# A change to a kernel

A Trainium2 kernel in Tile. Each change is traced through the code before it is run; then its result is given, and at the end why.

## The inputs

From the reference program:

~~~python
kernel_name = 'mk_perceiver_d4_seqx_r4_16a352'
~~~

The reference program's inputs, by name, type and shape:

~~~text
x: float32 [2, 64, 256]
ctx_768: float32 [2, 1024, 192]
mask_BxS2_bk0: bool [2, 1024]
L0_xattn_ln_x_g: float32 [192]
L0_xattn_ln_x_b: float32 [192]
L0_xattn_ln_l_g: float32 [256]
L0_xattn_ln_l_b: float32 [256]
L0_xattn_qn_g: float32 [64]
L0_xattn_kn_g: float32 [64]
L0_xattn_Wq: float32 [256, 256]
L0_xattn_Wkv: float32 [512, 192]
L0_xattn_Wlkv: float32 [512, 256]
L0_xattn_Wo: float32 [256, 256]
L0_xattn_bo: float32 [256]
L0_attn_Wq: float32 [256, 512]
L0_attn_Wkv: float32 [256, 128]
L0_attn_Wo: float32 [512, 256]
L0_attn_norm_w: float32 [256]
L0_attn_norm_b: float32 [256]
L0_attn_out_norm_w: float32 [256]
L0_attn_out_norm_b: float32 [256]
L0_ffn_router_w: float32 [8, 256]
L0_ffn_w1: float32 [8, 256, 512]
L0_ffn_w2: float32 [8, 512, 256]
L1_xattn_Wq: float32 [256, 256]
L1_xattn_bq: float32 [256]
L1_xattn_Wk: float32 [192, 256]
L1_xattn_bk: float32 [256]
L1_xattn_Wv: float32 [192, 256]
L1_xattn_bv: float32 [256]
L1_xattn_Wo: float32 [256, 256]
L1_xattn_bo: float32 [256]
L1_attn_W: float32 [32, 256]
L1_attn_b: float32 [32]
L1_ffn_gate_w: float32 [256, 8]
L1_ffn_w1: float32 [8, 256, 1024]
L1_ffn_b1: float32 [8, 1024]
L1_ffn_w2: float32 [8, 1024, 256]
L1_ffn_b2: float32 [8, 256]
L2_xattn_w_q: float32 [256, 1024]
L2_xattn_w_k: float32 [192, 1024]
L2_xattn_w_v: float32 [192, 1024]
L2_xattn_w_o: float32 [1024, 256]
L2_xattn_b_o: float32 [256]
L2_attn_qkv_w: float32 [256, 768]
L2_attn_qkv_b: float32 [768]
L2_attn_qn_scale: float32 [16]
L2_attn_qn_bias: float32 [16]
L2_attn_kn_scale: float32 [16]
L2_attn_kn_bias: float32 [16]
L2_attn_ttt_gate: float32 [256, 1024]
L2_attn_ttt_val: float32 [256, 1024]
L2_attn_ttt_proj: float32 [1024, 256]
L2_attn_proj_w: float32 [256, 256]
L2_attn_proj_b: float32 [256]
L2_ffn_router_w: float32 [8, 256]
L2_ffn_w_gate: float32 [8, 512, 256]
L2_ffn_w_up: float32 [8, 512, 256]
L2_ffn_w_down: float32 [8, 256, 512]
L3_xattn_Wq: float32 [256, 256]
L3_xattn_bq: float32 [256]
L3_xattn_Wk: float32 [192, 256]
L3_xattn_bk: float32 [256]
L3_xattn_Wv: float32 [192, 256]
L3_xattn_bv: float32 [256]
L3_xattn_W1: float32 [256, 512]
L3_xattn_b1: float32 [512]
L3_xattn_W2: float32 [512, 256]
L3_xattn_b2: float32 [256]
L3_attn_Wz: float32 [256, 256]
L3_attn_bz: float32 [256]
L3_attn_Wh: float32 [256, 256]
L3_attn_bh: float32 [256]
L3_ffn_Wg: float32 [256, 8]
L3_ffn_bg: float32 [8]
L3_ffn_W0: float32 [8, 256, 1024]
L3_ffn_b0: float32 [8, 1024]
L3_ffn_W1: float32 [8, 256, 1024]
L3_ffn_b1: float32 [8, 1024]
L3_ffn_W2: float32 [8, 1024, 256]
L3_ffn_b2: float32 [8, 256]
~~~

## The kernel

This version passes the check below. Parts that the changes do not touch are left out, as marked.

~~~python
from contextlib import ExitStack, contextmanager
import concourse.bass as bass
import concourse.tile as tile
from concourse import mybir
from concourse.masks import make_identity
from concourse._compat import with_exitstack
F32 = mybir.dt.float32
U8 = mybir.dt.uint8
BF16 = mybir.dt.bfloat16
U32 = mybir.dt.uint32
AF = mybir.ActivationFunctionType
ALU = mybir.AluOpType
# ... lines 13 to 35 left out
_SMALL = [("l0f", 8), ("l1f", 8), ("l2f", 8), ("l3f", 8), ("l1a", 32)]
def _places(columns):
    at, places = 0, {}
# ... lines 39 to 43 left out
COL, N_COL = _places(_COL)
SMALL, N_SMALL = _places(_SMALL)
@with_exitstack
def tile_perceiver(ctx: ExitStack, tc: tile.TileContext, i: dict, out: bass.AP):
    nc = tc.nc
    const = ctx.enter_context(tc.tile_pool(name="const", bufs=1))
    xpool = ctx.enter_context(tc.tile_pool(name="x", bufs=2))
    tok = ctx.enter_context(tc.tile_pool(name="tok", bufs=2))
    small = ctx.enter_context(tc.tile_pool(name="small", bufs=4))
    wpool = ctx.enter_context(tc.tile_pool(name="w", bufs=1))
    def stage_pool(**given):
        return tc.tile_pool(reuse_waits="tile", **given)
    psum_now = {"split": None, "scope": ctx.enter_context(ExitStack())}
    @contextmanager
    def psum(pairs, singles):
        if psum_now["split"] != (pairs, singles):
            scope = psum_now["scope"]
            scope.close()
            psum_now.update(
                split=(pairs, singles),
                a=scope.enter_context(stage_pool(name="ps_a", bufs=pairs, space=PSUM)),
                b=scope.enter_context(stage_pool(name="ps_b", bufs=singles, space=PSUM)),
            )
        yield
    def bank():
        return psum_now["b"].tile([P, 512], F32, tag="b", name="bank")
# ... lines 70 to 80 left out
    def evacuate_affine(dst, src, scale, bias):
        turn[0] ^= 1
        if turn[0]:
            nc.vector.tensor_scalar(dst, src, scale, bias, ALU.mult, ALU.add)
        else:
            nc.scalar.activation(dst, src, AF.Identity, bias=bias, scale=scale)
    def evacuate_bias(dst, src, bias):
# ... lines 88 to 90 left out
        else:
            nc.scalar.activation(dst, src, AF.Identity, bias=bias, scale=1.0)
    W_BUFS = {"w8": 6, "w4": 4, "w2": 6}
    def weight(name, index=None):
        src = i[name] if index is None else i[name][index]
# ... lines 96 to 98 left out
        tag = "w2" if size <= 2048 else "w4" if size <= 4096 else "w8"
# ... lines 100 to 115 left out
        at, n = ROW[name]
        return rows[:, at : at + n]
    def col(name, k=0):
        at, _ = COL[name]
        return cols[:, at + k : at + k + 1]
    def router(name, c):
        at, n = SMALL[name]
# ... lines 123 to 133 left out
    nc.gpsimd.affine_select(
        out=heads, in_=heads, pattern=[[-16, 8]], compare_op=ALU.is_ge, fill=0.0, base=0,
        channel_multiplier=1,
    )
    nc.gpsimd.affine_select(
        out=heads, in_=heads, pattern=[[16, 8]], compare_op=ALU.is_ge, fill=0.0, base=15,
# ... lines 140 to 149 left out
    place = const.tile([P, 1], F32, name="place")
    nc.gpsimd.iota(
        place, pattern=[[0, 1]], base=0, channel_multiplier=1,
# ... lines 153 to 156 left out
    for k in range(6, -1, -1):
        bit = bits[:, k : k + 1]
        nc.vector.tensor_scalar(bit, place, float(1 << k), None, ALU.is_ge)
        nc.vector.scalar_tensor_tensor(place, bit, -float(1 << k), place, ALU.mult, ALU.add)
# ... lines 161 to 174 left out
    def table_for(func, behind):
        nc.scalar.activation(junk, behind, func, scale=0.0)
    def rstd_of(var, n=1, then=None, bias=eps, scale=1.0):
        root, r = stat(n, "root"), stat(n, "rstd")
        nc.scalar.activation(root, var, AF.Sqrt, bias=bias, scale=scale)
# ... lines 180 to 199 left out
        for at in range(0, n, 4):
# ... lines 201 to 213 left out
    def residual(x, ps, bias=None):
# ... lines 215 to 222 left out
    def in_written_order(behind=None):
        traced = nc.cur_bb.bb.instructions
        first = len(traced)
        last = {}
        for ins in reversed(traced):
            if ins.engine == ET.PE:
                last[ET.PE] = ins
                break
        yield last
        def put_behind(ins, other):
            tc.add_manual_dep(
                ins, other.name,
                mybir.DependencyInfo(
                    mybir.DependencyClass.NoSync, mybir.DependencyReason.DATA
                ),
                reason="in_written_order",
            )
        for ins in nc.cur_bb.bb.instructions[first:]:
            if ins.engine in (ET.PE, ET.DVE, ET.Activation, ET.Pool):
                if ins.engine in last:
                    put_behind(ins, last[ins.engine])
                elif behind and ins.engine == ET.PE:
                    for other in behind.values():
                        if other.engine != ET.Pool:
                            put_behind(ins, other)
                last[ins.engine] = ins
    def keep_busy(n, ps=None):
        if ps is None:
            ps = bank()
        for _ in range(n):
            nc.tensor.matmul(ps[:, :D], ones, ctxA[:, 0, 0, :D], start=True, stop=True)
    waiting = []
# ... lines 255 to 259 left out
    def gate(xT, name, bias=None):
        ps = bank()
# ... lines 262 to 271 left out
        nc.scalar.activation(th, diff, AF.Tanh, scale=0.5)
        at = small.tile([P, 8], U32, tag="at", name="at")
# ... lines 274 to 284 left out
        ps = bank()
# ... lines 286 to 288 left out
        ps = bank()
        nc.tensor.matmul(ps[:, :D], cT, b2, start=True, stop=True)
        return residual(x, ps[:, :D])
    class Mix:
        def __init__(self, x, comb):
            self.x, self.comb = x, comb
# ... lines 295 to 303 left out
        ps = bank()
# ... lines 305 to 311 left out
    def context_values(ps, w, b, t, us=(0, 1)):
# ... lines 313 to 321 left out
    class NarrowKeys:
        def __init__(self, v_pool, bk):
            self.kT = {}
            self.v = v_pool.tile([P, NB, 2, 4, D], F32, name="n_v")
            self.bk = bk
        def room(self, pool, pieces):
            for c, b in pieces:
                self.kT[c, b] = pool.tile([P, 2, 512], F32, name=f"n_kT{c}{b}")
# ... lines 330 to 399 left out
    class NarrowKeysAhead(NarrowKeys):
        def evict_keys(self, dst, src, bias):
            nc.scalar.activation(dst, src, AF.Identity, bias=bias, scale=1.0)
        def evict_values(self, dst, src):
            nc.scalar.copy(dst, src)
    def steps(work, n=9):
        for _, _ in zip(range(n), work):
            pass
    PAIRS, OVER = 4, 4
    class Counting:
        def __init__(self, pool):
            def made(n, name):
                return pool.tile([P, n], F32, name=name)
            self.count = made(P, "count1")
            nc.gpsimd.iota(
                self.count, pattern=[[1, P]], base=1, channel_multiplier=0,
                allow_small_or_imprecise_dtypes=True,
            )
            self.upto = made(P, "upto")
            nc.gpsimd.affine_select(
                out=self.upto, in_=ones, pattern=[[1, P]], compare_op=ALU.is_ge, fill=0.0,
                base=0, channel_multiplier=-1,
            )
            p = made(1, "pcol")
            nc.gpsimd.iota(
                p, pattern=[[0, 1]], base=0, channel_multiplier=1,
                allow_small_or_imprecise_dtypes=True,
            )
            p32 = made(1, "pmod")
            for k, src in ((5, p), (6, p32)):
                nc.vector.scalar_tensor_tensor(
                    p32, bits[:, k : k + 1], -float(1 << k), src, ALU.mult, ALU.add
                )
            is_of = made(8, "is_of")
            nc.vector.tensor_scalar(is_of, iota8, p32, None, ALU.is_equal)
            self.first_of = is_of[:, :PAIRS]
            self.change = made(PAIRS, "change")
            nc.vector.tensor_tensor(
                self.change, is_of[:, PAIRS:], is_of[:, :PAIRS], ALU.subtract
            )
            self.p, self.p32 = p, p32
            self.less_sums = made(24, "less_sums")
        def router_sums(self):
# ... lines 443 to 449 stand in the diff
    class Shelf:
        def __init__(self, name, order, place, more=None):
            self.name, self.order, self.place, self.more = name, order, place, more
            self.at = {}
        def room(self, tag, n):
            if tag == "more":
                return self.more.tile([P, n], F32, name="more_w")
            return wpool.tile([P, n], F32, tag=tag, bufs=W_BUFS[tag], name=f"{self.name}_w_sb")
        def keep(self, key, t, wide):
            self.at[key] = lambda c, f: t[:, c * wide + f.start : c * wide + f.stop]
        def load(self, r):
            for n in self.order:
                src = i[f"{self.name}_w{n}"]
                _, _, chunks, wide = src.shape
                for j in range(2):
                    t = self.room(self.place(r, n), chunks * wide)
                    nc.sync.dma_start(t, src[r + PAIRS * j].rearrange("p c f -> p (c f)"))
                    self.keep((r, j, n), t, wide)
        def fetch(self, j, n, index, pool):
            src = i[f"{self.name}_w{n}"]
            _, _, chunks, wide = src.shape
            if pool is None:
                t = self.room("more", chunks * wide)
            else:
                t = pool.tile([P, chunks * wide], F32, name=f"m_w{n}")
            nc.gpsimd.indirect_dma_start(
                t, None, src.rearrange("e p c f -> (e p) (c f)"),
                bass.IndirectOffsetOnAxis(ap=index[:, j : j + 1], axis=0),
                bounds_check=8 * P - 1, oob_is_err=False,
            )
            self.keep((OVER, j, n), t, wide)
    def quarter_tile(j):
        return slice(j * 32, j * 32 + 32), j
    class Level:
        def __init__(self, name, act, width, gated, least, biases=None, b2=None, bias=None):
            self.name, self.act, self.width, self.gated = name, act, width, gated
            self.least, self.step = least, 64 - least
            self.biases, self.b2, self.bias = biases, b2, bias
        def room_for_sums(self):
            low, high = slice(0, 512), slice(512, 1024)
            ps = two_banks()
            if self.width == 512:
                return [[(ps[:, low], 1, low, 0), (ps[:, high], 1, high, 1)]]
            if not self.gated:
                return [[(ps[:, low], 1, low, 0), (ps[:, high], 1, high, 1)]]
            other = two_banks()
# ... lines 496 to 505 left out
    def experts(level, x, shelf, pool, over_pool, fill):
        count, width, name = consts.count, level.width, level.name
# ... lines 508 to 516 left out
        def hidden(r, half, tiles):
            for part, n, f, _ in half:
                for c in range(2):
                    for s, j in tiles:
                        nc.tensor.matmul(
                            part[s], xg[r][:, c, s], shelf.at[r, j, n](c, f),
# ... lines 523 to 525 left out
        def add_biases(r, halves):
            for half in halves:
                for part, _, _, k in half:
# ... lines 529 to 533 left out
        def gates(r, half, h):
            if r not in prods:
                prods[r] = pool.tile([P, width], F32, name="m_prod", bufs=2)
            if not level.gated:
                for k, (part, _, _, _) in enumerate(half):
# ... lines 539 to 568 left out
        def out_of(r, ps, tiles):
            last = width // P - 1
            for f in range(last + 1):
                for s, j in tiles:
                    nc.tensor.matmul(
                        ps[s, :D], hT[r][:, f, s], shelf.at[r, j, 2](f, slice(0, D)),
                        start=(f == 0), stop=(f == last),
# ... lines 576 to 580 left out
            if level.b2 is not None:
                nc.tensor.matmul(acc, cT, level.b2, start=True, stop=False, skip_group_check=True)
        def scatter(r):
            nc.tensor.matmul(
                acc, from_slot[:, r], y[r], start=(r == 0 and level.b2 is None),
                stop=(r >= PAIRS - 1), skip_group_check=True,
            )
        def read_split(r):
            split[r] = nc.values_load(
                split_at[0:1, r : r + 1], engines=[ET.PE], min_val=0, max_val=1,
                skip_runtime_bounds_check_because="a comparison wrote it",
            )
        def by_tiles(r, behind, work):
            with tc.If(split[r] == 1) as shared:
                with in_written_order(behind):
                    work(level.tiles_of(True))
            with shared.Else():
                with in_written_order(behind):
                    work(level.tiles_of(False))
        with in_written_order() as done:
# ... lines 601 to 613 stand in the diff
            accumulate(ps[:, :8], [(xT[:, c, :], router(name, c)) for c in range(2)])
            lg, best = stat(8, "logits"), stat(8, "best")
            nc.vector.scalar_tensor_tensor(
                lg, consts.less_sums_of(name), mv[:, 0:1], ps[:, :8], ALU.mult, ALU.add
            )
            if level.bias is None:
                nc.vector.tensor_scalar(lg, lg, r_, None, ALU.mult)
            else:
                nc.vector.scalar_tensor_tensor(lg, lg, r_, level.bias, ALU.mult, ALU.add)
            nc.vector.max(best, lg)
            at = small.tile([P, 8], U32, tag="at", name="at")
            nc.vector.max_index(at, best, lg)
            atf = stat(8, "atf")
            nc.vector.tensor_copy(atf, at)
            first, second, mask = (pool.tile([P, 8], F32, name=f"m_m{k}") for k in range(3))
            nc.vector.tensor_scalar(first, iota8, atf[:, 0:1], None, ALU.is_equal)
            nc.vector.scalar_tensor_tensor(
                mask, iota8, atf[:, 1:2], first, ALU.is_equal, ALU.add
            )
            away = pool.tile([P, 8], F32, name="m_away")
# ... lines 634 to 636 left out
            nc.scalar.activation(th, diff, AF.Tanh, scale=0.5)
            fill(1)
            ps = bank()
            nc.tensor.matmul(ps[:, 8:16], ones, mask, start=True, stop=True)
            nc.tensor.matmul(ps[:, :8], consts.upto, mask, start=True, stop=False)
            nc.tensor.matmul(ps[:, :8], ident, away, start=False, stop=True)
            fill(2)
# ... lines 644 to 676 left out
            def owned(r):
# ... lines 678 to 680 left out
                nc.vector.tensor_scalar(
                    own[r], count, limit[:, r : r + 1], consts.change[:, r : r + 1],
                    ALU.is_gt, ALU.mult,
                )
                nc.vector.tensor_scalar(
                    own[r], own[r], consts.first_of[:, r : r + 1], None, ALU.add
# ... lines 687 to 707 left out
            more = pool.tile([P, 8], F32, name="m_more")
            any_over = small.tile([P, 1], U32, tag="any", name="any_over")
            most = stat(name="g_most")
            nc.vector.tensor_tensor(more, number, limit, ALU.subtract)
            nc.vector.tensor_reduce(most, more, AX.X, ALU.max)
# ... lines 713 to 729 left out
        def over_features():
            mine, upto_e, off = (pool.tile([P, 8], F32, name=f"m_n{k}") for k in range(3))
            nc.vector.tensor_scalar(mine, more, 32.0, None, ALU.is_gt)
            nc.vector.scalar_tensor_tensor(mine, more, 0.0, mine, ALU.is_gt, ALU.add)
# ... lines 734 to 742 left out
            index = small.tile([P, 4], U32, tag="index", name="index")
            nc.vector.tensor_scalar(index, expert, float(P), consts.p, ALU.mult, ALU.add)
# ... lines 745 to 751 left out
            place = stat(2, "place_over")
            for k, m in enumerate((first, second)):
                nc.vector.scalar_tensor_tensor(
                    mine, m, 1.0, off, ALU.mult, ALU.mult, accum_out=place[:, k : k + 1]
                )
            over, over_w, one_w = (
                pool.tile([P, P], F32, name=n) for n in ("over", "over_w", "one_w")
            )
            nc.vector.tensor_scalar(over, count, place[:, 0:1], None, ALU.is_equal)
            nc.vector.tensor_scalar(over_w, over, w[:, 0:1], None, ALU.mult)
            nc.vector.tensor_scalar(
                one_w, count, place[:, 1:2], w[:, 1:2], ALU.is_equal, ALU.mult
            )
            nc.vector.scalar_tensor_tensor(
                over, count, place[:, 1:2], over, ALU.is_equal, ALU.add
            )
            nc.vector.tensor_tensor(over_w, over_w, one_w, ALU.add)
            gather(OVER, over)
# ... lines 770 to 773 left out
            if level.biases is not None:
                own[OVER] = pool.tile([P, P], F32, name="own_over")
                nc.vector.tensor_scalar(
                    own[OVER].rearrange("p (k s) -> p k s", k=4),
                    expert.unsqueeze(2).to_broadcast([P, 4, 32]), consts.p32, None, ALU.is_equal,
                )
                add_biases(OVER, sums)
            for j in range(4):
                for n in (1, 0) if level.gated and width == 1024 else (1,):
                    shelf.fetch(j, n, index, over_pool)
# ... lines 784 to 787 left out
            return index
        def over_outputs(index):
            for k in range(turns):
                turn(OVER, k)
            po = bank()
            for j in range(4):
                shelf.fetch(j, 2, index, over_pool)
                out_of(OVER, po, [quarter_tile(j)])
            take_y(OVER, po)
            scatter(OVER)
        seen = done
        for h, half in enumerate(sums):
            by_tiles(0, seen, lambda tiles: hidden(0, half, tiles))
            with in_written_order() as seen:
# ... lines 802 to 804 left out
                if half is sums[-1]:
                    ways_back()
                    gather(1)
                    for k in range(turns):
                        if k == turns - 1:
                            fill(3)
                        turn(0, k)
                    sums = open_sums(1)
        for r in range(1, PAIRS):
            for h, half in enumerate(sums):
                by_tiles(r, seen, lambda tiles: hidden(r, half, tiles))
                with in_written_order() as seen:
                    gates(r, half, h)
                    if r == 1 and h == 0:
                        start_sum()
                    if h == len(sums) - 1:
                        if r + 1 < PAIRS:
                            gather(r + 1)
                        po = bank()
            by_tiles(r - 1, seen, lambda tiles: out_of(r - 1, po, tiles))
            with in_written_order() as seen:
                take_y(r - 1, po)
                for k in range(turns):
# ... lines 828 to 853 stand in the diff
    with psum(2, 4), stage_pool(name="l0x", bufs=1) as pool, stage_pool(
        name="l0x_prep", bufs=2
    ) as prep, in_written_order():
        xh = pool.tile([P, NB, 2, 4, CD + 1], F32, name="xh")
        cx_dram = i["ctx"].rearrange("p (b n t) d -> p b n t d", b=NB, n=2)
        wv = pool.tile([CH + 1, 2, D], F32, name="l0x_wv")
        m8 = pool.tile([P, NB, NK], U8, name="m8")
        wk = weight("l0x_wk")
        wlkv = weight("l0x_wlkv")
        wq = weight("l0x_wq")
        for b in range(NB):
            nc.sync.dma_start(ctxA[:, b], i["ctxA"][:, b])
            nc.sync.dma_start(ctxB[:, b], i["ctxB"][:, b])
            for t in (0, 2):
                for n in range(2):
                    nc.sync.dma_start(
                        xh[:, b, n, t : t + 2, :CD], cx_dram[:, b, n, t : t + 2, :]
                    )
        nc.sync.dma_start(m8, i["mask"].partition_broadcast(P))
        nc.sync.dma_start(wv[:CH], i["l0x_wv"])
        wo = weight("l0x_wo")
# ... lines 875 to 971 left out
        def turn_keys(g):
            n = 2 if g == LAT else 4
            for c in range(2):
# ... lines 975 to 979 left out
                if g == LAT:
                    nc.scalar.activation(kTl[:, c, :], ps[:, :P], AF.Copy, scale=col("l0x_kg"))
                    for h in range(2):
                        r = half[h]
                        nc.scalar.activation(
                            qx[r, c, :, r],
                            ps[r, P : 2 * P].rearrange("p (b q) -> p b q", b=NB),
                            AF.Copy, scale=gq[r],
                        )
                else:
                    b, t = groups[g]
                    nc.scalar.activation(
                        kT[:, c, b, :, t : t + 2, :],
                        ps.rearrange("p (n t k) -> p n t k", n=2, t=2),
                        AF.Copy, scale=col("l0x_kg"),
# ... lines 995 to 1028 left out
        def softmax(k):
            main, extra = sc[k]
            b, _ = k
# ... lines 1032 to 1041 left out
            for n, keys in enumerate((slice(0, NK), slice(NK, NK + P))):
                nc.scalar.activation(
                    p[k][:, keys], p[k][:, keys], AF.Exp, bias=neg[:, 0:1], scale=-1.0,
# ... lines 1045 to 1055 left out
        def weigh(k):
            b, _ = k
            po = bank()
            accumulate(
                po[:, : CD + 1],
# ... lines 1061 to 1063 left out
            nc.vector.tensor_scalar(u[k], po[:, : CD + 1], rinv[k], None, ALU.mult)
# ... lines 1065 to 1086 left out
        for part in range(2):
# ... lines 1088 to 1091 left out
        ps = bank()
# ... lines 1093 to 1122 left out
        for g in range(4):
# ... lines 1124 to 1127 left out
            if g < 3:
                fill = kv1.values_apart(g // 2, 2 * (g % 2))
                steps(fill, 1)
# ... lines 1131 to 1148 left out
            if g < 3:
                steps(fill)
# ... lines 1151 to 1176 left out
        ps = bank()
# ... lines 1178 to 1180 left out
    kv1.room(ahead1.enter_context(stage_pool(name="l1x_k", bufs=1)), pieces)
    fill = [kv1.keys(0, 0), kv1.keys(0, 1), kv1.keys(1, 0), kv1.values(1, 2)]
    steps(fill[0], 3)
    with psum(2, 4), stage_pool(name="l0a", bufs=1) as pool, in_written_order():
# ... lines 1185 to 1189 left out
        steps(fill[1], 2)
        ps = bank()
# ... lines 1192 to 1197 left out
        ps = features(xlT, wkv, 0, 1)
# ... lines 1199 to 1201 left out
        for j in range(2):
            ps = features(xlT, wq, 2 * j, 2)
            dst = qT[j].rearrange("p c t -> p (c t)")
            if j == 0:
                nc.vector.tensor_scalar(dst, ps[:, :D], 0.125, None, ALU.mult)
                steps(fill[0])
            else:
                nc.scalar.activation(dst, ps[:, :D], AF.Identity, scale=0.125)
        own = [slice(b * S, (b + 1) * S) for b in range(NB)]
        ps = bank()
# ... lines 1212 to 1246 left out
        steps(fill[1])
        steps(fill[2], 2)
# ... lines 1249 to 1262 left out
        for g in range(2):
            po = [bank() for n in range(2)]
            for b in range(NB):
                for n in range(2):
                    nc.tensor.matmul(
                        po[n][own[n], :D].rearrange("p (m t) -> p m t", m=2)[:, :, own[b]],
                        v[own[n], own[b]], pT[g][own[n], :, own[b]], start=True, stop=True,
                    )
            nc.scalar.copy(oT[g][own[0]].rearrange("p m t -> p (m t)"), po[0][own[0], :D])
            nc.vector.tensor_copy(oT[g][own[1]].rearrange("p m t -> p (m t)"), po[1][own[1], :D])
        ps = bank()
# ... lines 1274 to 1277 left out
        steps(fill[2], 1)
        steps(fill[3], 1)
# ... lines 1280 to 1283 left out
        nc.scalar.activation(r, mv[:, 1:2], AF.Sqrt, bias=eps, scale=1.0)
        steps(fill[2])
# ... lines 1286 to 1293 left out
    with psum(2, 4), stage_pool(name="l0f", bufs=2) as pool:
        with in_written_order():
            xl = layernorm(x, then=AF.Gelu)
            steps(fill[3], 1)
            xlT = turned_rows(xl)
            steps(fill[3])
# ... lines 1300 to 1310 left out
    def narrow_attention(pool, att, x, wq, bq, bv, kv, gap, tail=()):
# ... lines 1312 to 1320 left out
        at = COL[bq][0]
# ... lines 1322 to 1328 left out
        sc, p, total, pT, part = {}, {}, {}, {}, {}
        def queries(ps, c):
            for n in range(2):
                for h in range(2):
# ... lines 1333 to 1337 left out
                    else:
                        nc.scalar.activation(
                            dst, src, AF.Identity, bias=bq_own[:, 4 * h + k : 4 * h + k + 1],
                            scale=one,
                        )
        def scores(r, busy=0):
            for u in (2 * r, 2 * r + 1):
                b, c, t = units[u]
                sc[u] = two_banks()
                if u % 2 == 0:
                    keep_busy(busy, sc[u])
# ... lines 1349 to 1363 left out
        def exponentials(u):
            if u % 4 == 0:
                total[u // 4] = stat(4, "total")
            nc.scalar.activation(
                p[u], p[u], AF.Exp, bias=sc[u], scale=-1.0,
# ... lines 1369 to 1376 left out
        def turn(u, k, busy=0):
# ... lines 1378 to 1383 left out
            keep_busy(busy, ps)
# ... lines 1385 to 1399 left out
        def spread(g):
            rinv = stat(4, "rinv")
            nc.vector.reciprocal(rinv, total[g])
            wide = att.tile([P, 4, 32], F32, tag="wide", bufs=2, name="wide")
            nc.gpsimd.tensor_copy(wide, rinv.unsqueeze(2).to_broadcast([P, 4, 32]))
            return wide
        def weigh_into(po, g, kcs):
            b, c, _ = units[4 * g]
            for kc in kcs:
                for t in range(4):
                    nc.tensor.matmul(
                        po[32 * t : 32 * t + 32, :P],
# ... lines 1412 to 1414 left out
        def weigh(g, k, wide=None):
            po = bank()
            weigh_into(po, g, range(4 * k, 4 * k + 4))
            if k == 0:
                nc.tensor.transpose(po[:, P : 2 * P], wide.rearrange("p t d -> p (t d)"), ident)
            return po
        def first_half(g, po):
            part[g] = att.tile([P, 2 * P], F32, tag="part", bufs=1, name="part")
            nc.vector.tensor_copy(part[g], po[:, : 2 * P])
            own = part[g][:, P:]
            nc.gpsimd.tensor_tensor(own, own, parity, ALU.mult)
        def second_half(g, po):
            nc.vector.tensor_tensor(part[g][:, :P], po[:, :P], part[g][:, :P], ALU.add)
        def heads_of(g, weighed=None):
            b, c, _ = units[4 * g]
# ... lines 1430 to 1437 left out
        with in_written_order():
            steps(gap, 3)
            xlT = turned_rows(layernorm(x, then=AF.Exp))
            steps(gap)
# ... lines 1442 to 1448 left out
            for r in range(rounds):
                g, k = r // 2 - 1, r % 2
                mine, other = 2 * r, 2 * r + 1
                more = r + 1 < rounds
                if g >= 0 and k == 0:
                    wide = spread(g)
                exponentials(other)
                if more:
# ... lines 1457 to 1459 left out
                if g >= 0:
                    po = weigh(g, k, wide)
                    (second_half if k else first_half)(g, po)
                if more:
                    exponentials(mine + 2)
                    largest(other + 2)
                else:
                    wide = spread(g + 1)
# ... lines 1468 to 1474 left out
            part[g] = att.tile([P, 2 * P], F32, tag="part", bufs=1, name="part")
            ps = two_banks()
            nc.tensor.transpose(ps[:, :P], wide.rearrange("p t d -> p (t d)"), ident)
            nc.vector.tensor_tensor(part[g][:, P:], ps[:, :P], parity, ALU.mult)
            po = two_banks()
            weigh_into(po, g, range(8))
            steps(tail, 1)
            heads_of(g, po)
            steps(tail)
        return oT
    ahead = ExitStack()
    kv3 = NarrowKeysAhead(
        ahead.enter_context(stage_pool(name="l3x_v", bufs=1, side="right")), "l3x_bk"
    )
    kv3.wv = weight("l3x_wv")
    fill = [kv3.values_of(0, 0), kv3.values_of(0, 1), kv3.values(0, 2), kv3.values(1, 0)]
    with psum(3, 2), stage_pool(name="l1x", bufs=1) as pool, stage_pool(
        name="l1x_att", bufs=3
    ) as att:
        wq, wo = weight("l1x_wq"), weight("l1x_wo")
        oT = narrow_attention(
            pool, att, x, wq, "l1x_bq", "l1x_bv", kv1, kv1.keys(1, 1), fill[0]
        )
        ps = bank()
        accumulate(ps[:, :D], [(oT[:, c, :], wo[:, c, :]) for c in range(2)])
        x = residual(x, ps[:, :D], row("l1x_bo"))
    ahead1.close()
    consts = Counting(ctx.enter_context(stage_pool(name="counting", bufs=1)))
    bias_scope = ExitStack()
    l1f_bs = bias_scope.enter_context(stage_pool(name="l1f_bs", bufs=1)).tile(
        [64, 512], F32, name="l1f_bs"
    )
    shelf = Shelf(
        "l1f", (1, 2), lambda r, n: "more" if (r, n) in ((1, 2), (2, 1)) else "w8",
        bias_scope.enter_context(stage_pool(name="l1f_more", bufs=4)),
    )
    with psum(2, 4), stage_pool(name="l1a", bufs=1) as pool, in_written_order():
        steps(fill[0], 1)
        steps(fill[1], 2)
        xl = layernorm(x, then=AF.Exp)
        steps(fill[0])
        xlT = turned_rows(xl)
        ps = bank()
# ... lines 1518 to 1524 stand in the diff
            nc.gpsimd.memset(t, 0.0)
        rows_of = pool.tile([P, S], F32, name="l1a_rows")
        w = moved[0][:, 3 : 3 + 32]
        nc.vector.tensor_tensor(w, ps[:, :32], row("l1a_b"), ALU.add)
        nm, tot, ri = stat(name="l1a_nm"), stat(name="l1a_tot"), stat(name="l1a_ri")
# ... lines 1530 to 1535 stand in the diff
            first = moved[k][:, :width]
            four = bass.AP(
                tensor=first.tensor, offset=first.offset, ap=[first.ap[0], [1, width], [n, 4]]
            )
            terms = pool.tile([P, S, 4], F32, name="l1a_terms")[:, :width]
            nc.vector.tensor_tensor(
                terms, four, digit[:, k].unsqueeze(1).to_broadcast([P, width, 4]), ALU.mult
            )
            dst = rows_of if k == 2 else moved[k + 1][:, 12 * n : 12 * n + width]
            nc.vector.tensor_reduce(dst, terms, AX.X, ALU.add)
        own = [slice(b * S, (b + 1) * S) for b in range(NB)]
        bandT = pool.tile([P, P], F32, name="bandT")
        nc.gpsimd.memset(bandT, 0.0)
        turned = [bank() for b in range(NB)]
        for b in range(NB):
            nc.tensor.matmul(
                turned[b][own[b], :S], rows_of[own[b]], ident[own[b], own[b]],
                start=True, stop=True,
            )
        nc.vector.reciprocal(ri, tot)
        nc.scalar.copy(bandT[own[0], own[0]], turned[0][own[0], :S])
# ... lines 1557 to 1563 stand in the diff
    shelf.load(0)
    nc.sync.dma_start(l1f_bs, i["l1f_bs"])
    for r in range(1, PAIRS):
        shelf.load(r)
# ... lines 1568 to 1576 stand in the diff
        )
    bias_scope.close()
    with psum(2, 4), stage_pool(name="l2x", bufs=1) as pool, stage_pool(
        name="l2x_att", bufs=2
    ) as att, in_written_order():
        wq, wk, wv, wo = l2x_w
        crows = pool.tile([P, 16, CD + 1], F32, name="l2x_ctx")
        nc.sync.dma_start(crows[:, :, :CD], i["ctx"])
        nc.gpsimd.memset(crows[:, :, CD:], 1.0)
        qT = pool.tile([P, 8, P], F32, name="l2x_qT")
        qA = pool.tile([P, 8, NB, 2, S], F32, name="l2x_qA")
        qB = pool.tile([P, 8, NB, 2, S], F32, name="l2x_qB")
        oT = [pool.tile([P, P], F32, name=f"l2x_oT{j}") for j in range(8)]
        units = [(j, b) for j in range(8) for b in range(NB)]
        sc, mx, turned_mx, shifts, p, po, u, uT = {}, {}, {}, {}, {}, {}, {}, {}
        def queries(at):
            ps = features(xlT, wq, at, 4)
            dst = qT[:, at : at + 4, :].rearrange("p c t -> p (c t)")
            nc.vector.tensor_scalar(dst[:, :D], ps[:, :D], 0.125, None, ALU.mult)
            nc.scalar.activation(dst[:, D:], ps[:, D:], AF.Copy, scale=0.125)
        def through_keys(at, part):
# ... lines 1598 to 1653 left out
        def weigh(k, kcs):
            _, b = units[k]
            if kcs[0] == 0:
                po[k] = bank()
            for kc in kcs:
                nc.tensor.matmul(
                    po[k][:, : CD + 1], p[k][:, kc // 4, kc % 4, :], crows[:, b * 8 + kc, :],
                    start=(kc == 0), stop=(kc == 7),
                )
        def take_u(k):
            rinv = stat(name="rinv")
            nc.vector.reciprocal(rinv, po[k][:, CD : CD + 1])
            u[k] = att.tile([P, CD], F32, tag="u", name="l2x_u")
            nc.vector.tensor_scalar(u[k], po[k][:, :CD], rinv, None, ALU.mult)
# ... lines 1668 to 1699 left out
        last = kv3.values(1, 2)
        steps(last, 2)
        xlT = turned_rows(layernorm(x, then=AF.Exp))
        steps(last)
# ... lines 1704 to 1741 left out
    kv3.room(ahead.enter_context(stage_pool(name="l3x_k", bufs=1)), [(0, 0), (1, 0)])
    with psum(2, 4), stage_pool(name="l2t", bufs=1) as pool, stage_pool(
        name="l2t_ns", bufs=2
    ) as nsp:
# ... lines 1746 to 1750 left out
        LR, NS_STEPS, STEPS = 0.1, 5, 2
# ... lines 1752 to 1755 left out
        def act(tag, name, bufs=1):
# ... lines 1757 to 1796 left out
        with in_written_order():
            fill = [kv3.keys(0, 0), kv3.keys(0, 1)]
            steps(fill[0], 3)
            xlT = turned_rows(layernorm(x))
            psk = project(1)
            steps(fill[0])
# ... lines 1803 to 1805 left out
            steps(fill[1], 2)
# ... lines 1807 to 1809 left out
            steps(fill[1], 1)
# ... lines 1811 to 1813 left out
            steps(fill[1])
# ... lines 1815 to 1817 left out
        ps = bank()
# ... lines 1819 to 1828 left out
        def opened(w, inT, more=(), ps=None, feats=range(8)):
            if ps is None:
                ps = two_banks()
            for f in feats:
                terms = [(w[:, c, f * P : (f + 1) * P], inT[:, c, :]) for c in range(2)]
                terms += [(chunk(rows_, f), e) for rows_, e in more]
# ... lines 1835 to 1878 left out
        def over_features(dst, one, two, n=8):
            accumulate(dst, [(chunk(one, f), chunk(two, f)) for f in range(n)])
# ... lines 1881 to 1888 left out
        class Chain:
            def __init__(self, name, gram, m, part):
                self.name, self.m = name, m
                self.n = nsp.tile([P, P], F32, tag=f"{name}_n", bufs=1, name="ns_n0")
                nc.scalar.copy(self.n, gram)
                junk = nsp.tile([P, P], F32, tag="j", bufs=1, name="ns_junk")
                nc.vector.scalar_tensor_tensor(
                    junk, gram, 1.0, m, ALU.mult, ALU.mult, accum_out=part
                )
            def state(self):
                return nsp.tile([P, 3 * P], F32, tag=f"{self.name}_s", name="ns_s")
            def norm(self, part):
# ... lines 1901 to 1915 left out
                self.scale = inv
            def steps(self):
                for it in range(NS_STEPS):
                    last = it == NS_STEPS - 1
                    s = self.s
                    ps = bank()
                    nc.tensor.matmul(
                        ps[:, :P], s[:, P : 2 * P], s[:, 2 * P :], start=True, stop=True
                    )
                    pT = nsp.tile([P, P], F32, tag=f"{self.name}_p", name="ns_p")
                    ab = nsp.tile([P, P], F32, tag=f"{self.name}_ab", bufs=1, name="ns_ab")
                    nc.vector.scalar_tensor_tensor(
                        ab, s[:, 2 * P :], NS_B, eye_a, ALU.mult, ALU.add
                    )
                    nc.vector.scalar_tensor_tensor(pT, ps[:, :P], NS_C, ab, ALU.mult, ALU.add)
                    yield
                    n = P if last else 2 * P
                    ps = bank()
                    if it == 0:
                        nc.tensor.matmul(ps[:, P:n], pT, s[:, P:n], start=True, stop=True)
                        nc.tensor.transpose(ps[:, :P], pT, ident)
                    else:
                        nc.tensor.matmul(ps[:, :n], pT, s[:, :n], start=True, stop=True)
                    self.s = new = self.state()
                    nc.scalar.copy(new[:, :n], ps[:, :n])
                    self.c = new[:, :P]
                    yield
                    if last:
                        return
                    pa = new[:, P : 2 * P]
                    ps = bank()
                    nc.tensor.matmul(ps[:, :P], pT, pa, start=True, stop=True)
                    nc.tensor.matmul(ps[:, P : 2 * P], pa, pT, start=True, stop=True)
                    nc.scalar.copy(new[:, P:], ps[:, : 2 * P])
                    yield
# ... lines 1951 to 1956 left out
        for step in range(STEPS):
# ... lines 1958 to 1971 left out
            if past:
# ... lines 1973 to 1975 left out
                over_features(ps[:, :P], past[0]["hT"], hT)
# ... lines 1977 to 1990 left out
            if past:
                ps = bank()
                over_features(ps[:, :P], past[0]["yT"], dpT, 2)
# ... lines 1994 to 1999 left out
            part = nsp.tile([P, 3], F32, name="part")
            ps = bank()
            over_features(ps[:, :P], dpT, dpT, 2)
# ... lines 2003 to 2005 left out
            over_features(ps[:, :P], hT, hT)
# ... lines 2007 to 2012 left out
            for k, (name, sT) in enumerate((("va", svT), ("ga", sgT)), 1):
                ps = bank()
                over_features(ps[:, :P], sT, sT)
# ... lines 2016 to 2022 left out
            turns(*(c.steps() for c in chains))
            for name, ch in (("ev", chains[1]), ("eg", chains[2])):
# ... lines 2025 to 2027 left out
                nc.vector.tensor_scalar(e, ps[:, : 2 * P], ch.scale, None, ALU.mult)
# ... lines 2029 to 2032 left out
            nc.vector.tensor_scalar(y, ps[:, :D], chains[0].scale, None, ALU.mult)
            old["y"] = y
            if step + 1 < STEPS:
# ... lines 2036 to 2041 left out
                nc.vector.tensor_scalar(yT, ps[:, :D], chains[0].scale, None, ALU.mult)
# ... lines 2043 to 2046 left out
        one, two = past
        opened(w_gate, q_T, first_update, aq, range(3, 8))
        a = closed(aq, two["sg"], two["eg"][:, :P])
        bps = closed(opened(w_val, q_T, [(one["sv"], one["ev"][:, :P])]), two["sv"], two["ev"][:, :P])
        hT = act("h", "h")
        hidden(a, bps, act("sg1", "sig"), act("s", "s"), hT)
        ps = bank()
        for k, old in enumerate(past):
            over_features(chunk(ps, k), old["hT"], hT)
        cross = pool.tile([P, 2 * P], F32, tag="dpT", name="crosses")
        nc.vector.tensor_copy(cross, ps[:, : 2 * P])
        ps = bank()
        for c in range(2):
            accumulate(
                chunk(ps, c),
                [(w_proj[:, f, c * P : (c + 1) * P], chunk(hT, f)) for f in range(8)]
                + [(chunk(old["y"], c), chunk(cross, k)) for k, old in enumerate(past)],
            )
        oT = pool.tile([P, D], F32, tag="dp0", name="l2t_oT")
        nc.scalar.copy(oT, ps[:, :D])
        ps = bank()
# ... lines 2068 to 2074 stand in the diff
    last_shelf = Shelf("l3f", (1, 0, 2), lambda r, n: "more" if r % 2 else "w8")
    last_shelf.load(0)
# ... lines 2077 to 2087 stand in the diff
        wq, w1, w2, wz, wh = l3x_w
        oT = narrow_attention(
            pool, att, x, wq, "l3x_bq", "l3x_bv", kv3, kv3.keys(1, 1)
        )
        hT = [pool.tile([P, P], F32, name=f"l3x_hT{f}") for f in range(4)]
        with in_written_order():
            ps = [bank(), bank()]
            for c in range(2):
                for f in range(4):
                    nc.tensor.matmul(
                        ps[f % 2][:, f // 2 * P : (f // 2 + 1) * P],
                        w1[:, c, f * P : (f + 1) * P], oT[:, c, :],
                        start=(c == 0 and f < 2), stop=(c == 1), skip_group_check=True,
                    )
            for f in range(4):
                src = ps[f % 2][:, f // 2 * P : (f // 2 + 1) * P]
                if f % 2:
                    nc.scalar.activation(
                        hT[f], src, AF.Relu, bias=col("l3x_b1", f), scale=1.0
                    )
                else:
# ... lines 2109 to 2114 left out
    ahead.close()
    last_shelf.more = ctx.enter_context(stage_pool(name="l3f_more", bufs=6))
    last_shelf.load(1)
    last_const = ctx.enter_context(stage_pool(name="l3f_const", bufs=1))
    l3f_bs = last_const.tile([P, 512], F32, name="l3f_bs")
    nc.sync.dma_start(l3f_bs, i["l3f_bs"])
    with psum(2, 4), stage_pool(name="l3a", bufs=1) as pool:
        with in_written_order():
            xl = layernorm(x, then=AF.Sigmoid)
            keep_busy(3)
            xlT = turned_rows(xl)
            keep_busy(1)
# ... lines 2127 to 2136 left out
            for c in range(2):
                nc.scalar.activation(
                    z[:, c, :], psz[:, c * P : (c + 1) * P], AF.Sigmoid, bias=col("l3a_bz", c), scale=1.0
                )
                nc.scalar.activation(
                    a[:, c, :], psz[:, c * P : (c + 1) * P], AF.Sigmoid, bias=nbz[:, c : c + 1],
                    scale=-1.0,
# ... lines 2144 to 2155 left out
            keep_busy(7)
# ... lines 2157 to 2159 left out
            keep_busy(1)
            x = residual(x, ps[:, :D])
    last_shelf.load(2)
    last_shelf.load(3)
    with psum(2, 4), stage_pool(name="l3f", bufs=1) as pool:
        x = experts(
            Level("l3f", AF.Silu, 1024, True, 0, biases=l3f_bs, b2=l3f_b2, bias=row("l3f_bg")),
            x, last_shelf, pool, None, lambda k: keep_busy((1, 4, 2, 2)[k]),
        )
    nc.sync.dma_start(out, x)
def layout(inputs):
# ... lines 2171 to 2278 left out
    a["rows"] = np.concatenate([row[name] for name, _ in _ROW])
    by_head = lambda n: np.stack([np.tile(g[f"L2_attn_{m}_{n}"], 8) for m in ("qn", "kn")], axis=1)
    twice = lambda v: np.concatenate([v, v]).reshape(128, 1)
    col = {
# ... lines 2283 to 2292 left out
        "l2t_scale": by_head("scale"), "l2t_bias": by_head("bias"),
    }
    a["cols"] = np.concatenate([col[name] for name, _ in _COL], axis=1)
# ... lines 2296 to 2311 left out
~~~

## The check

Each version is built for the chip and then run in the instruction-level simulator with its race detector on. The run must end, and the outputs must be finite and agree with the reference within bounds. A version can fail by a data race, a semaphore race, a deadlock, NaN or inf, wrong values, a read of memory that it has not written, or a refusal by the build. The simulator fills memory that was never written with NaN and refuses most reads of bytes that still belong to an earlier tile. Tile gives a tile its slot at its first write; tiles of one tag take their slots in the order in which the code first writes them, while other ready work may be reordered; a deadlock over slots is found when the kernel is built.

## Change 1, to the kernel above

~~~diff
--- before.py
+++ after.py
@@ -443,7 +443,7 @@
             ps = bank()
             at = SMALL["l1f"][0]
             accumulate(ps[:, :24], [(ones, routers[:, c, at : at + 24]) for c in range(2)])
-            nc.vector.tensor_scalar(self.less_sums, ps[:, :24], -1.0, None, ALU.mult)
+            nc.scalar.activation(self.less_sums, ps[:, :24], AF.Copy, scale=-1.0)
         def less_sums_of(self, name):
             at = SMALL[name][0] - SMALL["l1f"][0]
             return self.less_sums[:, at : at + 8]
@@ -601,13 +601,13 @@
             ps = bank()
             for c in range(2):
                 nc.tensor.transpose(ps[:, c * P : (c + 1) * P], x[:, c * P : (c + 1) * P], ident)
-            fill(0)
             xT = tok.tile([P, 2, P], F32, tag="xT", name="xT")
             st, mv = stat(6, "bn_st"), stat(2, "bn_mv")
             nc.vector.bn_stats(st, x)
             nc.vector.bn_aggr(mv, st)
             nc.vector.tensor_copy(xT.rearrange("p c t -> p (c t)"), ps[:, :D])
             r_ = rstd_of(mv[:, 1:2], 1, level.act)
+            fill(0)
             xl = tok.tile([P, D], F32, tag="xl", name="xl")
             nc.vector.tensor_scalar(xl, x, mv[:, 0:1], r_, ALU.subtract, ALU.mult)
             ps = bank()
@@ -828,26 +828,29 @@
                     turn(r, k)
                 if r + 1 < PAIRS:
                     sums = open_sums(r + 1)
-                scatter(r - 1)
                 if r == PAIRS - 1:
-                    po = bank()
                     some = nc.values_load(
                         any_over[0:1, 0:1],
                         engines=[ET.PE, ET.Activation, ET.DVE, ET.Pool],
                         min_val=0, max_val=1,
                         skip_runtime_bounds_check_because="a comparison wrote it",
                     )
+                scatter(r - 1)
+        with tc.If(some == 0) as none:
+            pass
+        with none.Else():
+            with in_written_order(seen):
+                index = over_features()
+        po = bank()
         by_tiles(PAIRS - 1, seen, lambda tiles: out_of(PAIRS - 1, po, tiles))
-        with in_written_order():
+        with in_written_order() as seen:
             take_y(PAIRS - 1, po)
             scatter(PAIRS - 1)
-        given = None
-        for part in (lambda _: over_features(), over_outputs):
-            with tc.If(some == 0) as none:
-                pass
-            with none.Else():
-                with in_written_order():
-                    given = part(given)
+        with tc.If(some == 0) as none:
+            pass
+        with none.Else():
+            with in_written_order(seen):
+                over_outputs(index)
         return residual(x, acc)
     ahead1 = ExitStack()
     kv1 = NarrowKeysAhead(ahead1.enter_context(stage_pool(name="l1x_v", bufs=1)), "l1x_bk")
@@ -1518,7 +1521,6 @@
         accumulate(ps[:, :32], [(xlT[:, c, :], router("l1a", c)) for c in range(2)])
         steps(fill[1])
         steps(fill[2], 2)
-        consts.router_sums()
         steps_of = [1, 4, 16]
         moved = [pool.tile([P, 3 * n + S], F32, name=f"l1a_moved{n}") for n in steps_of]
         for t in moved:
@@ -1530,6 +1532,7 @@
         nc.vector.tensor_reduce(nm, w, AX.X, ALU.max, negate=True)
         nc.scalar.activation(w, w, AF.Exp, bias=nm, scale=1.0, accum_out=tot)
         steps(fill[2])
+        consts.router_sums()
         width = 32
         for k, n in enumerate(steps_of):
             width = min(width + 3 * n, S)
@@ -1557,7 +1560,6 @@
         nc.vector.tensor_copy(bandT[own[1], own[1]], turned[1][own[1], :S])
         ps = bank()
         nc.tensor.matmul(ps[:, :D], bandT, xl, start=True, stop=True)
-        steps(fill[3], 2)
         x_new = xpool.tile([P, D], F32, tag="x", name="x_new")
         nc.vector.scalar_tensor_tensor(x_new, ps[:, :D], ri, x, ALU.mult, ALU.add)
         x = x_new
@@ -1568,9 +1570,8 @@
     l2x_w = [weight(f"l2x_w{n}") for n in "qkvo"]
     with psum(2, 4), stage_pool(name="l1f", bufs=1) as pool:
         def fill_l1f(k):
-            if k == 0:
-                steps(fill[3])
-            keep_busy((1, 4, 2, 1)[k])
+            steps(fill[3], (0, 1, 1, 1)[k])
+            keep_busy((1, 1, 0, 1)[k])
         x = experts(
             Level("l1f", AF.Gelu, 1024, False, 32, biases=l1f_bs, b2=l1f_b2),
             x, shelf, pool, None, fill_l1f,
@@ -2068,7 +2069,11 @@
         accumulate(ps[:, :D], [(chunk(oT, c), w_out[:, c, :]) for c in range(2)])
         x = residual(x, ps[:, :D], row("l2t_pb"))
     kv3.room(ahead.enter_context(stage_pool(name="l3x_k2", bufs=1)), [(0, 1), (1, 1)])
-    shelf = Shelf("l2f", (1, 2), lambda r, n: "w8" if n == 1 else "w4")
+    more_scope = ExitStack()
+    shelf = Shelf(
+        "l2f", (1, 2), lambda r, n: "w8" if n == 1 else "w4" if r < 2 else "more",
+        more_scope.enter_context(stage_pool(name="l2f_more", bufs=4)),
+    )
     for r in range(PAIRS):
         shelf.load(r)
     l3x_w = [weight(n) for n in ("l3x_wq", "l3x_w1", "l3x_w2", "l3a_wz", "l3a_wh")]
@@ -2077,11 +2082,10 @@
     with psum(2, 4), stage_pool(name="l2f", bufs=1) as pool:
         last = kv3.keys(1, 0)
         def fill_l2f(k):
-            if k < 3:
-                steps(last, (3, 1, 0)[k])
-            keep_busy((0, 4, 2, 1)[k])
+            steps(last, (0, 2, 1, 1)[k])
+            keep_busy((1, 0, 1, 1)[k])
         x = experts(Level("l2f", AF.Silu, 512, True, 32), x, shelf, pool, pool, fill_l2f)
-        steps(last)
+    more_scope.close()
     with psum(3, 2), stage_pool(name="l3x", bufs=1) as pool, stage_pool(
         name="l3x_att", bufs=3
     ) as att:
~~~

### Trace

1. Hunks in order.
 - `router_sums`: the evacuation of `ps[:, :24]` into `less_sums` moves from VectorE to ScalarE.
 - Head of `experts`: `fill(0)` moves from before the `xT` copy to after `rstd_of`.
 - Tail of `experts`: `over_features` moves ahead of `out_of(3)`, `take_y(3)` and `scatter(3)`; `over_outputs(index)` stays after them; `values_load` precedes `scatter(2)`; `po = bank()` moves out of the block.
 - l1a: `router_sums()` moves behind the Exp; `steps(fill[3], 2)` goes.
 - `fill_l1f`: steps become 0,1,1,1, with busy counts 1,1,0,1.
 - l2f shelf: n = 2 of r = 2, 3 goes to a new pool `l2f_more`, 4 slots, closed after l2f.
 - `fill_l2f`: steps become 0,2,1,1; the final `steps(last)` goes.

2. Is the ScalarE form legal and equal? `nc.scalar.activation(self.less_sums, ps[:, :24], AF.Copy, scale=-1.0)` reads fp32 PSUM and writes fp32 SBUF. The Trainium skill says ScalarE computes `func(scale * in + bias)` and may read PSUM, so the result is the same negated sum. The writer still runs in l1a, before `less_sums_of(name)` is read in l1f. Its new place holds one bank briefly; `turned` takes two banks later, out of four. Equal values.

3. Does moving `fill(0)` disturb `ps`? The transposes fill `ps[:, :D]`, and `tensor_copy` reads it before the fill's matmuls are written. With 0 steps, `zip(range(0), work)` takes nothing from the generator. `keep_busy(1)` takes another bank and multiplies `ones` with `ctxA`, both old. Nothing of xT is touched.

4. Do the generators still finish? `steps(work, n)` zips the range first, so n calls advance exactly n.
 - `fill[3]` is `kv3.values(1, 0)`. Before: 2 calls, then up to 9. After: 1+1+1 = 3 calls, with `fill(1)`, `fill(2)` and `fill(3)` each met once. The `fill(3)` call sits under `half is sums[-1]` and `k == turns - 1`, so once.
 - `last` is `kv3.keys(1, 0)`. Before: 3, 1, 0, then up to 9. After: 2+1+1 = 4 calls.
 The bodies are left out. Other uses fit these counts: keys are stepped 3 and the rest, 2 and the rest, or 2, 1 and the rest; values 1, 1 and the rest, or 2 and the rest. A fifth key piece or a fourth value piece would leave `kT` or `v` unwritten for l3x. No printed line shows one, so this remains a doubt and no finding.

5. Operands of the delayed fills: `kv3.wv` must still be live in l1f. The later `last = kv3.values(1, 2)` in l2x is another `values` call on the same object, so delaying one call need not be the weight's last use. `kT` for the remaining pieces is given room by `l3x_k2` before l2f. Destinations exist when written.

6. Is `over_features` too early? It reads `more`, `first`, `second`, `w`, `count` and `any_over`'s value, all made before the r loop. It runs `gather(OVER, over)` and `add_biases(OVER, sums)`. By then the r = 3 iteration has run `hidden(3)`, `gates(3)` and the loop of `turn(3, k)`. `m_prod` has two slots: r = 2 and r = 3 hold them, and r = 2's was last used in `turn(2, k)`, so OVER's can be given out.

7. Can OVER's tiles overwrite r = 3's before use? `hT[3]` is still needed by `out_of(3)`. `hT` is filled by `turn`, and `turn(OVER, k)` stands in `over_outputs`, after `out_of(3)` and `take_y(3)`. `y[OVER]` is also made there. So neither tag gets ahead of its reader.

8. Slots of `l1f_more` (four). Loads (1,2) and (2,1) for two j fill them. OVER's n = 1 fetches take four more slots, needing the release of (1,2) and (2,1). Their last reads are `out_of(1)` in the r = 2 trip and `hidden(2)` in that trip, both before the moved Else. The n = 2 fetches follow in `over_outputs`, as before. No wait reaches forward to `out_of(3)`. For l2f, the fetches go to `pool`, apart from `l2f_more`.

9. `some`: loaded on PE, Activation, DVE and Pool in the r == 3 trip, then used in two Ifs with a PE-only split If between. The over work issues its fetch from `nc.gpsimd`, so no engine outside the list is conditional. `index`, assigned in the first Else while tracing, is passed to the second; at run time both go by the same value.

10. PSUM accumulation. `acc` receives scatter(0..2), then OVER's first part uses other banks, then scatter(3), then scatter(OVER). The skill's rule that `first_mm` clears a whole bank by quadrants matters only for the same bank; `acc` is a live tile with its own bank. With `skip_group_check=True`, `stop` has no effect on accumulation. `po` gets its slot at its first write, in the `out_of(3)` If, as every other `po` does.

11. `seen` handed to the first Else is the dictionary of the last loop block, ending in `scatter(2)` on PE. The edges are NoSync and run from earlier to later instructions, so among themselves they close no cycle. The block after `out_of(3)` rebinds `seen` to its own dictionary, which `over_outputs` follows.

12. l2f shelf. n = 2: r = 0, 1 take four `w4` tiles in four slots; r = 2, 3 take four `more_w` tiles in four slots. Key `(r, j, n)` is unchanged. `more_scope` opens after `l3x_k2`, the l2f pool opens and closes inside it, then it closes before l3x: nested properly, and `out_of(3)` has been traced by then.

13. Space. Each w2 tile is 4 × 256 × 4 = 4096 bytes, so `l2f_more` adds 16 KiB during l2f. `l3f_more` in the passing code takes six 8 KiB slots plus 2 KiB of bias beside a width-1024 gated pool, with kv3 closed. l2f has kv3 (16 KiB values, 16 KiB keys), 16 KiB more and 12 KiB of fetch tiles, about 60 against 50, but half the width, which saves 4 KiB on `m_prod` alone and more on `hT`. The total cannot be formed from printed lines; an overflow is possible, not shown.

14. Weighing: no printed line yields a certain fault. The riskiest new access is `over_features` ahead of `out_of(3)`; it is closed by `turn(OVER, k)` standing in `over_outputs`. The remaining doubts are the piece count of the generators and the 16 KiB. The forecast is that the version will pass.

Verdict before the run: it passes the check (chance of passing: 77 in 100).

### Result

The version deadlocked.

~~~text
DeadlockException: Deadlock detected!
Tile more_w_6482 (needed by I-6436, BassTileConditionalBlock from kernel.py::839) is waiting for a slot of tag 'more_w' (without tag= or offset=, a tile's tag is its name) of pool 'l3f_more' (bufs=6); only 2 of that tag's slots are held (by more_w_5970, more_w_5972), but this control-flow block can't start until as many are free as its body uses.
If the tiles on a line above must be live at the same time, raise bufs= for their tag or give some of them another tag.
  line 2312, in kernel: with tile.TileContext(nc) as tc:
~~~

## Trying a fix

A control-flow block waits for `more_w` slots of `l3f_more` (bufs=6); only `more_w_5970` and `more_w_5972` are held. The block is likely the Else around `over_features()`: for gated width 1024 it fetches n = 1, 0 for four j, eight tiles through six slots, so it needs all six free. `load(3)` puts six tiles there. `hidden(3)` ends the four of n = 1, 0; the two of n = 2 wait for `out_of(3)`, which change 1 moved behind this block. Each waits for the other. The repair here keeps `(3, j, 2)` out of `l3f_more`. `w8` has six equally large slots, freed by r = 2 without this block, and costs no space. The four `l1f_more` tiles end earlier; l2f fetches into `pool`.

~~~diff
--- before.py
+++ after.py
@@ -2078,5 +2078,7 @@
         shelf.load(r)
     l3x_w = [weight(n) for n in ("l3x_wq", "l3x_w1", "l3x_w2", "l3a_wz", "l3a_wh")]
-    last_shelf = Shelf("l3f", (1, 0, 2), lambda r, n: "more" if r % 2 else "w8")
+    last_shelf = Shelf(
+        "l3f", (1, 0, 2), lambda r, n: "more" if r % 2 and (r, n) != (3, 2) else "w8"
+    )
     last_shelf.load(0)
     with psum(2, 4), stage_pool(name="l2f", bufs=1) as pool:
~~~

`l3f_more` then carries six tiles of r = 1 and four of r = 3, all last read by `out_of(1)` and `hidden(3)`, before the block; six slots are free. The two `w8` tiles wait for `hidden(2)` and are needed only in `out_of(3)`, so no cycle arises. Space is unchanged. What remains is a fault behind this one: slots of left-out tiles in l3f, or the step counts of the key and value generators. Chance of passing: 80 in 100.

The patched version passed the check.

The run confirms that the deadlock is gone and that the version passes; it was not run on a chip. The patch cures the fault for the check and keeps the change, at the price that `(3, j, 2)` now share `w8` with r = 2. "all last read by `out_of(1)` and `hidden(3)`" is false: the r = 1 tiles of n = 1, 0 end with `hidden(1)`. The block did not have to be called likely: the message names line 839, and counted from the header of change 1's hunk that line is the `with tc.If(some == 0) as none:` whose Else holds `over_features()`. That `out_of(3)` could not be scheduled ahead of that block is inferred from the new order and from the deadlock; the message does not print it. No hunk was tested alone.

## Why change 1 failed

The message gives the rule: a control-flow block "can't start until as many are free as its body uses". It counts all slots that the body uses before the body begins, so a tile read only behind the block must not hold one of them. The original kernel had the same shelf and the same fetches, protected by running `out_of(PAIRS - 1, ...)` before `over_features`.

On a chip. The build stops while the instructions are being ordered, so no program exists and nothing reaches a chip.

The trace in hindsight. Step 8 went wrong: "No wait reaches forward to `out_of(3)`." It checked `l1f_more`, where r = 3 has no tile in "more", and l2f, whose fetches go to `pool`. The third caller, l3f, was not examined for slots, though step 13 cites its six. Its shelf line, its `bufs=6`, the `None` in its call and the fetch loop were all printed.

Step 6 asked whether `over_features` was too early, but tested only its inputs and `m_prod`. Step 14 then called the move ahead of `out_of(3)` closed by `turn(OVER, k)`; the weight slots that `out_of(3)` still held in l3f left it open. The doubts of steps 4 and 13, piece counts and the extra 16 KiB, are closed for the check by the patched version, which keeps both edits.

To carry over. When a conditional block that allocates tiles is moved ahead of a consumer, count for every caller of the shared function the slots of the block's tag still held by tiles which that consumer reads; the block needs its body's slots free before it starts.
